# Projection weights split by contraction half, with part of the first step's low-part work moved to GpSimd and the vector queue reordered

A Trainium2 kernel in raw Bass, reviewed for correctness before it was run.

## The reference

~~~python
import numpy as np
import jax
import jax.numpy as jnp
def _softmax(x, axis=-1):
    return jax.nn.softmax(x, axis=axis)
def _gelu(x):
    return jax.nn.gelu(x, approximate=True)
def _silu(x):
    return jax.nn.silu(x)
def _sigmoid(x):
    return jax.nn.sigmoid(x)
def _layernorm(x, axis=-1, eps=1e-05):
    m = jnp.mean(x, axis=axis, keepdims=True)
    v = jnp.var(x, axis=axis, keepdims=True)
    return (x - m) / jnp.sqrt(v + eps)
def _scatter_add(tgt, idx, src, axis=0):
    return tgt.at[idx].add(src)
def _segment_sum(src, seg, n):
    return jax.ops.segment_sum(src, seg, n)
kernel_name = 'mk_gps_d1_gnn_r16_05cc9f'
def setup_inputs(seed: int=0):
    np.random.seed(seed)
    _w = jnp.asarray
    def _rec_inputs():
        import jax
        import jax.numpy as jnp
        _gk = jax.random.key(seed)
        x = -6.415e-05 + 1 * jax.random.normal(jax.random.fold_in(_gk, 1), (625, 1024), jnp.float32)
        _s = jax.random.randint(jax.random.fold_in(_gk, 2), (10000,), 0, 625, jnp.int32)
        _d = jax.random.randint(jax.random.fold_in(_gk, 3), (10000,), 0, 625, jnp.int32)
        _loop = jnp.arange(625, dtype=jnp.int32)
        src = jnp.concatenate([_s, _d, _loop])
        dst = jnp.concatenate([_d, _s, _loop])
        _o = jnp.argsort(dst, stable=True)
        src = src[_o]
        dst = dst[_o]
        return (x, src, dst)
    x, src, dst = _rec_inputs()
    def _L0_gnn_setup():
        import jax, jax.numpy as jnp
        import numpy as np
        NEG_SLOPE = 0.1
        EPS = 1e-05
        key = jax.random.key(seed)
        k1, k2, k3, k4, k5 = jax.random.split(key, 5)
        N, E, DIN, DOUT = (625, 10000, 1024, 1024)
        x = jax.random.normal(k1, (N, DIN), dtype=jnp.float32)
        W = jax.random.normal(k2, (DIN, DOUT), dtype=jnp.float32) * 0.02
        a = jax.random.normal(k3, (1, 2 * DOUT), dtype=jnp.float32) * 0.02
        src = jax.random.randint(k4, (E,), 0, N, dtype=jnp.int64)
        dst = jax.random.randint(k5, (E,), 0, N, dtype=jnp.int64)
        return {'x': x, 'W': W, 'a': a, 'src': src, 'dst': dst}
    _L0_gnn_all = _L0_gnn_setup()
    _L0_gnn_in = {k: v for k, v in _L0_gnn_all.items() if k in ('W', 'a')}
    del _L0_gnn_all
    def _L0_mix_setup():
        import jax, jax.numpy as jnp
        import numpy as np
        B, N, D, H = (4, 256, 1024, 16)
        HD = D // H
        def _kernel(x):
            return jax.nn.elu(x) + 1.0
        key = jax.random.key(seed)
        k1, k2, k3, k4 = jax.random.split(key, 4)
        x = jax.random.normal(k1, (B, N, D), dtype=jnp.float32)
        w_qkv = jax.random.normal(k2, (3 * D, D), dtype=jnp.float32) * (1.0 / np.sqrt(D))
        w_out = jax.random.normal(k3, (D, D), dtype=jnp.float32) * (1.0 / np.sqrt(D))
        b_out = jax.random.normal(k4, (D,), dtype=jnp.float32) * 0.01
        return {'x': x, 'w_qkv': w_qkv, 'w_out': w_out, 'b_out': b_out}
    _L0_mix_all = _L0_mix_setup()
    _L0_mix_in = {k: v for k, v in _L0_mix_all.items() if k in ('w_qkv', 'w_out', 'b_out')}
    del _L0_mix_all
    def _L0_ffn_setup():
        import jax, jax.numpy as jnp
        import numpy as np
        B, S, H = (4, 128, 1024)
        E, K = (8, 2)
        I_R, I_S = (4 * H, 8 * H)
        CAP_FACTOR = 1.25
        SCALE = 1.0
        key = jax.random.key(seed)
        ks = jax.random.split(key, 9)
        std = 0.02
        return {'x': jax.random.normal(ks[0], (B, S, H), jnp.float32), 'router_w': std * jax.random.normal(ks[1], (E, H), jnp.float32), 'rg': std * jax.random.normal(ks[2], (E, H, I_R), jnp.float32), 'ru': std * jax.random.normal(ks[3], (E, H, I_R), jnp.float32), 'rd': std * jax.random.normal(ks[4], (E, I_R, H), jnp.float32), 'sg': std * jax.random.normal(ks[5], (H, I_S), jnp.float32), 'su': std * jax.random.normal(ks[6], (H, I_S), jnp.float32), 'sd': std * jax.random.normal(ks[7], (I_S, H), jnp.float32)}
    _L0_ffn_all = _L0_ffn_setup()
    _L0_ffn_in = {k: v for k, v in _L0_ffn_all.items() if k in ('router_w', 'rg', 'ru', 'rd', 'sg', 'su', 'sd')}
    del _L0_ffn_all
    return {'x': x, 'src': src, 'dst': dst, 'L0_gnn_W': _L0_gnn_in['W'], 'L0_gnn_a': _L0_gnn_in['a'], 'L0_mix_w_qkv': _L0_mix_in['w_qkv'], 'L0_mix_w_out': _L0_mix_in['w_out'], 'L0_mix_b_out': _L0_mix_in['b_out'], 'L0_ffn_router_w': _L0_ffn_in['router_w'], 'L0_ffn_rg': _L0_ffn_in['rg'], 'L0_ffn_ru': _L0_ffn_in['ru'], 'L0_ffn_rd': _L0_ffn_in['rd'], 'L0_ffn_sg': _L0_ffn_in['sg'], 'L0_ffn_su': _L0_ffn_in['su'], 'L0_ffn_sd': _L0_ffn_in['sd']}
def reference(x, src, dst, L0_gnn_W, L0_gnn_a, L0_mix_w_qkv, L0_mix_w_out, L0_mix_b_out, L0_ffn_router_w, L0_ffn_rg, L0_ffn_ru, L0_ffn_rd, L0_ffn_sg, L0_ffn_su, L0_ffn_sd):
    import jax
    import jax.numpy as jnp
    def _L0_gnn_ref(x, W, a, src, dst):
        import jax, jax.numpy as jnp
        import numpy as np
        NEG_SLOPE = 0.1
        EPS = 1e-05
        N = x.shape[0]
        d = W.shape[1]
        h = x @ W
        a_l, a_r = (a[0, :d], a[0, d:])
        al = h @ a_l
        ar = h @ a_r
        e = jnp.exp(-jax.nn.leaky_relu(al[src] + ar[dst], negative_slope=NEG_SLOPE))
        rowsum = jax.ops.segment_sum(e, src, num_segments=N)
        h_prime = jax.ops.segment_sum(e[:, None] * h[dst], src, num_segments=N)
        h_prime = h_prime / (rowsum[:, None] + EPS)
        return jax.nn.elu(h_prime)
    def _L0_mix_ref(x, w_qkv, w_out, b_out):
        import jax, jax.numpy as jnp
        import numpy as np
        B, N, D, H = (4, 256, 1024, 16)
        HD = D // H
        def _kernel(x):
            return jax.nn.elu(x) + 1.0
        b, n, d = x.shape
        qkv = x @ w_qkv.T
        qkv = qkv.reshape(b, n, 3, H, HD)
        q, k, v = (qkv[:, :, 0], qkv[:, :, 1], qkv[:, :, 2])
        q = _kernel(q)
        k = _kernel(k)
        kv = jnp.einsum('bnhd,bnhm->bhdm', k, v)
        z = 1.0 / (jnp.einsum('bnhd,bhd->bnh', q, k.sum(axis=1)) + 1e-06)
        out = jnp.einsum('bnhd,bhdm,bnh->bnhm', q, kv, z)
        out = out.reshape(b, n, d)
        return out @ w_out.T + b_out
    def _L0_ffn_ref(x, router_w, rg, ru, rd, sg, su, sd):
        import jax, jax.numpy as jnp
        import numpy as np
        B, S, H = (4, 128, 1024)
        E, K = (8, 2)
        I_R, I_S = (4 * H, 8 * H)
        CAP_FACTOR = 1.25
        SCALE = 1.0
        b, s, h = x.shape
        T = b * s
        capacity = max(int(CAP_FACTOR * T / E), 1)
        xf = x.reshape(T, h)
        eps = jnp.finfo(x.dtype).eps
        xn = xf * jax.lax.rsqrt(jnp.mean(xf * xf, axis=-1, keepdims=True) + eps)
        logits = xn @ router_w.T
        probs = jax.nn.softmax(logits, axis=-1)
        topk_p, topk_i = jax.lax.top_k(probs, K)
        rw = topk_p / jnp.sum(topk_p, axis=-1, keepdims=True)
        one_hot = jax.nn.one_hot(topk_i, E, dtype=x.dtype)
        mask = one_hot.sum(1)
        wdense = (one_hot * rw[..., None]).sum(1)
        sel = mask.T.astype(bool)
        order = jnp.argsort(~sel, axis=1, stable=True)
        dispatch = order[:, :capacity]
        count = sel.sum(axis=1)
        valid = (jnp.arange(capacity)[None, :] < count[:, None]).astype(x.dtype)
        xg = xf[dispatch]
        gate = jax.nn.silu(jnp.einsum('ech,ehi->eci', xg, rg))
        up = jnp.einsum('ech,ehi->eci', xg, ru)
        eout = jnp.einsum('eci,eih->ech', gate * up, rd)
        w = jnp.take_along_axis(wdense.T, dispatch, axis=1)
        contrib = eout * (w * valid)[..., None]
        routed = jnp.zeros_like(xf).at[dispatch.reshape(-1)].add(contrib.reshape(-1, h))
        shared = jax.nn.silu(x @ sg) * (x @ su) @ sd
        return shared + SCALE * routed.reshape(b, s, h)
    xn = _layernorm(x, axis=-1)
    x = x + _L0_gnn_ref(xn, L0_gnn_W, L0_gnn_a, src, dst) + _L0_mix_ref(xn[None], L0_mix_w_qkv, L0_mix_w_out, L0_mix_b_out)[0]
    x = x + _L0_ffn_ref(_layernorm(x, axis=-1)[None], L0_ffn_router_w, L0_ffn_rg, L0_ffn_ru, L0_ffn_rd, L0_ffn_sg, L0_ffn_su, L0_ffn_sd)[0]
    return x
_drawn_inputs = setup_inputs
def setup_inputs(seed=0):
    import zlib
    import numpy as np
    out = dict(_drawn_inputs(seed))
    spreads = {}
    factors = {'L0_mix_b_out': 2.704}
    for name, (base, spread) in spreads.items():
        noise = np.random.default_rng([zlib.crc32(name.encode()), seed]).standard_normal(out[name].shape)
        drawn = base * np.exp(spread * noise) if base else spread * noise
        out[name] = jnp.asarray(drawn.astype(out[name].dtype))
    for name, factor in factors.items():
        out[name] = (out[name] * factor).astype(out[name].dtype)
    return out
~~~

## The kernel before

This version passed the check below.

Parts that the change does not touch are left out, as marked.

~~~python
from contextlib import ExitStack
import numpy as np
import concourse.bass as bass
from concourse import mybir
F32 = mybir.dt.float32
F32R = mybir.dt.float32r
BF16 = mybir.dt.bfloat16
F16 = mybir.dt.float16
I32 = mybir.dt.int32
U32 = mybir.dt.uint32
ALU = mybir.AluOpType
ACT = mybir.ActivationFunctionType
AXX = mybir.AxisListType.X
P = 128
N = 625
TP = 125
NT = N // TP
D = 1024
KT = D // P
HALF = 512
E = 8
CAP = int(1.25 * N / E)
GROWS = 112
IR = 4 * D
IS = 8 * D
NE = 20625
U16 = mybir.dt.uint16
EC = NE // P
REST = NE - P * EC
EG = 27
NG = 6
ECP = EG * NG
LOW, HIGH = 16.0, 65536.0
SC = (N + 1) // 2
HW = 314
NP2 = 2 * HW
HALVES = ((0, HW), (HW, HW))
HEADS = 16
HD = 64
PAIRS = HEADS // 2
EPS = 1e-5
RMS_EPS = float(np.finfo(np.float32).eps)
FMAX = float(np.finfo(np.float32).max)
SLOPE = 0.1
Q = 4
RING = 7
UNITS = 33
U = 35
TOGETHER = 2
RAW = 8
BLK = 30
NPROD = 7
STEPS = E * Q
USED0 = RING + 1
ONE = 1
A0, X0, R0 = 0, 2, 6
T_BANK = (A0 + 1, A0)
TB = (5, 6, 7)
TB_Y = (1, 5, 0)
GW = 256
G_K, G_V, G_Q, G_OUT = 4, 8, 12, 16
ACT_CHUNKS = (3, 5, 7, 9, 11, 13, 15, 17, 19, 21, 23, 25)
SLOTS = 7
DVE_ONEHOTS = 2 * EG - len(ACT_CHUNKS)
VW = P + 2
FE_Q = 4 * NT
TRIPLES = ((0, 3), (3, 3), (6, 2))
RANK_BANK, TOK_BANK, LG_BANK = 0, 1, 1
LATE_TOK_BANK = R0
AGG_BANK = (7, 0, 1, 2)
V_BANK = (3, 4, 1, 2, 0)
KV_BANK = (3, 4, 1)
Q_PARTS = ((0, 1), (2,), (3,), ())
Q_BANK = (7, 2, 0, 3, 4, 1)
ATT_BANK = ((4, 1, 7), (2, 0, 3))
F_A11, F_S3, F_S2, F_A12, F_S1, F_A22, F_S4 = range(NPROD)
R_A11, R_A21, R_A22, R_A12 = range(4)
FACTOR_RAW = (R_A11, R_A21, R_A21, R_A12, R_A11, R_A22, R_A12)
SUM_BEFORE = (0, 1, 2, 0, 3, 0, 4)
B11, B21, T1, B22, T2, T3, T4 = range(NPROD)
FACTOR_TOK = (B11, T3, T2, B21, T1, T4, B22)
BLK_HI = (B11, B21, B22, T1, T3, T2, T4)
BLK_LO = (B11, B21, B22, T1, T3, T2, T4)
BANKS = ((X0, X0 + 1, X0 + 2, X0 + 3), (R0, R0 + 1, X0 + 2, X0 + 3))
TO_B, TO_E7, TO_C, TO_D = 1, 2, 3, 4
SPARE = 7
class Order:
    def __init__(self, s, gate, sd, rd, a_bank, seq=tuple(range(NPROD)), banks=BANKS, paired=False):
        self.s, self.gate, self.sd, self.rd = s, gate, sd, rd
        self.a_bank, self.seq, self.banks, self.paired = a_bank, seq, banks, paired
# ... lines 91 to 105 left out
    def block(self, u):
        return u if u <= self.s else u - (NPROD - 4)
    def raw(self, u):
        if self.shared(u):
            i = self.seq[u - self.s]
# ... lines 111 to 114 left out
STEP = Order(s=0, gate=(7, 15), sd=23, rd=25, a_bank=(A0, R0))
FIRST = Order(s=0, sd=7, gate=(9, 17), rd=25, a_bank=(A0, X0), seq=(F_A11, F_A12, F_S3, F_S2, F_S1, F_A22, F_S4),
              banks=((X0, X0 + 1, X0 + 2, X0 + 3), (R0, R0 + 1, X0 + 3, X0 + 2)), paired=True)
LAST = Order(s=24, gate=(0, 8), sd=31, rd=16, a_bank=(A0, X0))
def build(nc, x, src, dst, W, a, w_qkv, w_out, b_out, router_w, rg, ru, rd, sg, su, sd, out):
    ctx = ExitStack()
    sems = {}
    def sem(name):
        if name not in sems:
            sems[name] = ctx.enter_context(nc.semaphore(name))
# ... lines 125 to 184 left out
    C = place("C", [TP, NT, SC, 2], F32)
# ... lines 186 to 229 left out
    KV = place("KV", [P, PAIRS, VW], F32)
# ... lines 231 to 267 left out
    S = [place(f"S{i}", [TP, NT, E // 2, CAP], BF16, at=at) for i, at in enumerate((eout_at, eout_at))]
# ... lines 269 to 285 left out
    PS = [ctx.enter_context(nc.psum_tensor(f"ps{b}", [P, HALF], F32)) for b in range(8)]
    y_rows = nc.dram_tensor("y_rows", [N, D], F32).ap()
    eout_d = nc.dram_tensor("eout_d", [(E + 1) * CAP, D], F32).ap()
# ... lines 289 to 315 left out
    def group_done(engine, g):
        if G_Q <= g < G_OUT:
            engine.wait_ge(sem("q_ps"), 4 * (g - G_Q + 1))
        else:
            engine.wait_ge(sem("proj"), proj_n(g, NT - 1))
    def fill_banks(n):
        return TB if n < 2 * NT else TB[:2]
    def fill_bank(n):
        return turned_y(n - YT0, True) if n >= YT0 else PS[fill_banks(n)[n % len(fill_banks(n))]]
    def tokens_part(hi, lo, n, j):
        t, half = divmod(j, 2)
        s = (slice(None), slice(4 * half, 4 * half + 4), slice(t * TP, (t + 1) * TP))
# ... lines 328 to 334 left out
    YA = [sum(1 if t != 2 or h == 0 else 2 for t in range(NT) for h in range(2)
              if 2 * t + h <= j and not (h == 0 and t > 2)) for j in range(2 * NT)]
    YD = [sum(1 for t in (2, 3, 4) if 2 * t <= j) for j in range(2 * NT)]
    def turned_y(j, whole=False):
        bank = PS[TB_Y[j % 3]]
        return bank if whole else bank[:, 0:4 * TP].rearrange("p (k n) -> p k n", k=4)
    def f32(b):
        return y_in[b][:] if b in y_in else tok_32[b][:]
    def raw_at_(q, b):
        return raw[(q * BLK + b) % RAW]
    def raw_sem(q, b):
        return sem(f"raw_in{(q * BLK + b) % RAW}")
    def raw_full(e, q, b):
        return e * (16 * Q * BLK // RAW) + 16 * ((q * BLK + b) // RAW + 1)
    def weights_part(g, i):
        ks = slice(2 * i, 2 * i + 2)
        return wT_hi[g % 2][:, ks, :], wT_lo[g % 2][:, ks, :], quarter(g)[:, ks, :]
    def quarter(g):
        return wl[g // 2 % 2][:].rearrange("p (k n) -> p k n", k=KT)[:, :, (g % 2) * GW:(g % 2 + 1) * GW]
    block = ctx.enter_context(nc.Block())
    @block.sync
    def _(sp):
        sp.dma_start(src_i[:, 0:EC], src[0:P * EC].rearrange("(p c) -> p c", p=P)).then_inc(sem("src_in"), 16)
        sp.wait_ge(sem("pad_set"), 2)
        sp.dma_start(src_i[0:REST, EC:ECP], src[P * EC:NE].rearrange("(p c) -> p c", p=REST)).then_inc(sem("src_in"), 16)
        sp.wait_ge(sem("src_in"), 32)
        sp.wait_ge(sem("dst_in"), 32)
        for t in range(NT):
            for rows in (slice(0, GROWS), slice(GROWS, TP)):
                sp.dma_start(resid[rows, t, :], x_t[t, rows]).then_inc(sem("x_in"), 16)
        for n, v in enumerate(loads):
# ... lines 366 to 369 left out
        def step(e, q, order=STEP, part=slice(None)):
# ... lines 371 to 377 left out
            for b, v in list(enumerate(blocks))[part]:
                if order is FIRST and b == SPARE:
                    sp.wait_ge(sem("lo_done"), count(e, q, U, U + order.at(F_S2) + 1))
                elif b >= RAW:
                    sp.wait_ge(sem("lo_done"), count(e, q, U, U + order.last_unit[b - RAW] + 1))
                else:
                    sp.wait_ge(sem("lo_done"), count(e, q, U, STEP.last_unit[b - RAW + BLK] + 1))
                sp.dma_start(raw_at_(q, b)[:].rearrange("p (k n) -> p k n", k=v.shape[1]),
                             v).then_inc(raw_sem(q, b), 16)
# ... lines 387 to 400 left out
        SPLIT = (slice(0, GROWS), slice(GROWS, TP))
        for t in range(NT - 1):
            sp.wait_ge(sem("sd_added"), count(E - 1, Q - 1, 2 * NT, 2 * t + 2 + ONE))
            for rows in SPLIT:
                sp.dma_start(out_t[t, rows], resid[rows, t, :]).then_inc(sem("out_stored"), 16)
        for half in range(2):
            c = slice(half * HALF, (half + 1) * HALF)
            sp.wait_ge(sem("sd_added"), count(E - 1, Q - 1, 2 * NT, 2 * (NT - 1) + half + 1 + ONE))
            for rows in SPLIT:
                sp.dma_start(out_t[NT - 1, rows, c], resid[rows, NT - 1, c]).then_inc(sem("out_stored"), 16)
        sp.wait_ge(sem("out_stored"), 2 * 16 * (NT + 1))
    @block.gpsimd
    def _(pool):
        chain = [0]
        def link(ins):
            chain[0] += 1
            ins.then_inc(sem("pool_chain"), 1)
            pool.wait_ge(sem("pool_chain"), chain[0])
        nc.gpsimd.memset(src_i[:, EC:ECP], -2).then_inc(sem("pad_set"), 1)
        nc.gpsimd.memset(dst_i[:, EC:ECP], -2).then_inc(sem("pad_set"), 1)
        nc.gpsimd.iota(iota_h[:], [[1, 640]], base=0, channel_multiplier=0,
                       allow_small_or_imprecise_dtypes=True).then_inc(sem("iota_done"), 1)
        pool.wait_ge(sem("dst_in"), 32)
        pool.dma_start(a_bc[:], a[0, :].partition_broadcast(TP)).then_inc(sem("a_in"), 16)
        pool.dma_start(rw_in[:], router_w).then_inc(sem("rw_in"), 16)
        link(nc.gpsimd.memset(tok_cur[:], 0))
        nc.gpsimd.memset(pos_u[:], 0).then_inc(sem("pos_clear"), 1)
        link(nc.gpsimd.memset(ones[:], 1.0))
        link(nc.gpsimd.affine_select(out=ident[:], in_=ones[:], pattern=[[-1, P]], compare_op=ALU.is_equal,
# ... lines 430 to 441 left out
        link(nc.gpsimd.iota(tok_b[:, :, 1], [[1, NT]], base=0, channel_multiplier=0,
                            allow_small_or_imprecise_dtypes=True))
        nc.gpsimd.memset(rwT[:].bitcast(F32), 0.0).then_inc(sem("const_done"), 1)
        pool.wait_ge(sem("rwT_lo"), 1)
        pool.dma_start(b_bc[:], b_out.partition_broadcast(TP)).then_inc(sem("b_in"), 16)
        pool.wait_ge(sem("b_in"), 16)
        pool.wait_ge(sem("xn_done"), NT)
        for t in range(NT):
            nc.gpsimd.tensor_tensor(resid[:, t, :], resid[:, t, :], b_bc[:], ALU.add).then_inc(sem("biased"), 1)
        pool.wait_ge(sem("agg_ps"), 2 * NT)
        nc.gpsimd.memset(vv[:, :, :, P:VW], 1.0).then_inc(sem("v_ones"), 1)
        pool.wait_ge(sem("tok_done"), 1)
        def gather():
            nc.gpsimd.indirect_dma_start(
                out=xg[:], out_offset=None, in_=y_rows,
                in_offset=bass.IndirectOffsetOnAxis(ap=tok_cur[:, 0:1], axis=0)).then_inc(sem("xg_in"), 16)
        link(nc.gpsimd.tensor_copy(tok_cur[0:CAP, :], tok_u[:, 0:1]))
        gather()
        pool.wait_ge(sem("tok_done"), 3)
        link(nc.gpsimd.memset(eout[:], 0.0))
        pool.sem_inc(sem("eout_clear"), 1)
        def turn_over(e):
            pool.wait_ge(sem("rd_added"), e * (2 * Q) + 2)
            pool.dma_start(eout_d[bass.ds(e * CAP, CAP), :], eout[:]).then_inc(sem("eout_stored"), 16)
            pool.wait_ge(sem("eout_stored"), e * 16 + 16)
            pool.sem_inc(sem("turns"), 1)
            nc.gpsimd.memset(eout[:], 0.0).then_inc(sem("eout_clear"), 1)
        with pool.Fori(0, E - 1) as e:
            turn_over(e)
            pool.wait_ge(sem("t_done"), e * (2 * Q) + 2 * Q)
            pool.sem_inc(sem("turns"), 1)
            nc.gpsimd.tensor_copy(tok_cur[0:CAP, :], tok_u[:, bass.ds(e + 1, 1)]).then_inc(sem("tok_copied"), 1)
            pool.wait_ge(sem("tok_copied"), e + 1)
            pool.sem_inc(sem("turns"), 1)
            gather()
        turn_over(E - 1)
        pool.wait_ge(sem("rd_added"), 2 * Q * E + 2)
        pool.dma_start(eout_d[E * CAP:(E + 1) * CAP, :], eout[:]).then_inc(sem("eout_stored"), 16)
        pool.wait_ge(sem("eout_stored"), 16 * (E + 1))
        for t in range(NT):
            for c in range(2):
                if t >= 2:
                    last = (LAST.s - 2, LAST.s - 1, LAST.s + F_S1, LAST.s + F_A22, LAST.s + F_S4,
                            LAST.s + F_S4)[2 * (t - 2) + c]
                    pool.wait_ge(sem("lo_done"), count(E - 1, Q - 1, U, U + last + 1))
                nc.gpsimd.indirect_dma_start(
                    out=got[c][t][:], out_offset=None, in_=eout_d,
# ... lines 489 to 491 left out
    def _(act):
        def count_group(gr, between):
# ... lines 494 to 507 left out
            for dt in range(NT):
                act.wait_ge(sem("count_done"), gr * NT + dt + 1)
                if dt == 0 and gr >= 2:
                    act.wait_ge(sem("counted"), 2 * (gr - 1))
                nc.scalar.copy(v_int[gr % 2][:, dt, :], PS[dt][0:TP, 0:SC]).then_inc(sem("count_out"), 1)
        def w_hi(g):
            if g % 2 == 0:
                act.wait_ge(sem(f"wl_in{g // 2}"), 16)
            if g == 1:
                act.wait_ge(sem("counted"), 2 * NG)
            if g >= 2:
                act.wait_ge(sem("proj"), proj_n(g - 2, NT - 1))
            nc.scalar.copy(wT_hi[g % 2][:], quarter(g)).then_inc(sem("w_hi"), 1)
        def first_std():
            act.wait_ge(sem("var_done"), 1)
            nc.scalar.activation(rstd[:].unsqueeze(2), mv[:, :, 1:2], ACT.Sqrt).then_inc(sem("std_done"), 1)
        def split_hi(n, part):
            act.wait_ge(sem("turned"), n + 1)
            nc.scalar.copy(part[0], part[2]).then_inc(sem("turned_hi"), 1)
        def w_part(g, i):
            if i == 0:
                act.wait_ge(sem(f"wl_in{g // 2 % 2}"), 16 * (g // 4 + 1))
                group_done(act, g - 2)
            hi, lo, w = weights_part(g, i)
            nc.scalar.copy(hi, w).then_inc(sem("w_hi"), 1)
        def feature_exp(n, parts, cols):
            act.wait_ge(sem("fm_done"), n + 1)
# ... lines 535 to 538 left out
        def factor_hi(e, q, order, i):
# ... lines 540 to 543 left out
            else:
                act.wait_ge(raw_sem(q, r), raw_full(e, q, r))
            act.wait_ge(sem("unit_used"), count(e, q, U, u + 1 - RING + USED0))
            if order is FIRST and i in (F_A22, F_S4):
                act.wait_ge(sem("sums_y"), 4)
                act.wait_ge(sem("block_lo"), 2)
            nc.scalar.copy(c_hi[u % RING][:], raw_at_(q, r)[:]).then_inc(sem("hi_done"), 1)
        act.dma_start(dst_i[:, 0:EC], dst[0:P * EC].rearrange("(p c) -> p c", p=P)).then_inc(sem("dst_in"), 16)
        act.wait_ge(sem("pad_set"), 2)
# ... lines 553 to 561 left out
        act.wait_ge(sem("const_done"), 1)
        nc.scalar.copy(rw_half(0), rw_in[:].rearrange("p (k n) -> p k n", k=KT)).then_inc(sem("rwT_hi"), 1)
        w_hi(1)
        w_hi(2)
        for half in range(2):
            for t in range(NT):
                act.wait_ge(sem("proj"), proj_n(2 * half + 1, t))
                nc.scalar.copy(h[:, t, half * HALF:(half + 1) * HALF], PS[t][0:TP, :]).then_inc(sem("h_out"), 1)
                if half == 1 and t < 4:
                    w_part(G_K, t)
# ... lines 572 to 618 left out
        def copy_y(t):
            for half in range(2):
                act.wait_ge(sem("turned"), YT0 + 2 * t + half + 1)
                ps = turned_y(2 * t + half)
                for late, cols in enumerate(y_columns(t)):
                    if cols and not (half == 0 and late):
                        b = (B11, B21, None, B22)[2 * late + half]
                        nc.scalar.copy(f32(b)[:, :, cols[0]], ps[:, :, cols[1]]).then_inc(sem("y_copied"), 1)
        for t in range(NT):
            act.wait_ge(sem("var_done"), t + 2)
# ... lines 629 to 631 left out
        def block_hi(b):
# ... lines 633 to 637 left out
            else:
                act.wait_ge(sem("sums_y"), {T1: 1, T2: 2, T3: 3, T4: 4}[b])
            nc.scalar.copy(tok_hi[b][:], f32(b)).then_inc(sem("block_hi"), 1)
        def rms_root():
            act.wait_ge(sem("rms_done"), 1)
            nc.scalar.activation(rr["r"][:, 0:NT], rr["ms"][:, 0:NT], ACT.Sqrt).then_inc(sem("rms_sqrt"), 1)
        def logits_out(hf):
            act.wait_ge(sem("lgT_ps"), hf + 1)
            o, w = HALVES[hf]
            nc.scalar.copy(lgT[:, o:o + w], PS[hf][0:2 * E, 0:w]).then_inc(sem("lgT_out"), 1)
        def softmax_exp():
            act.wait_ge(sem("lg_done"), 1)
            nc.scalar.activation(rt["pr"][:], rt["lg"][:], ACT.Exp).then_inc(sem("pr_done"), 1)
        def step(e, q, order=STEP):
            def hi(u):
                if order.shared(u):
                    return factor_hi(e, q, order, order.seq[u - order.s])
                r = order.raw(u)
                act.wait_ge(raw_sem(q, r), raw_full(e, q, r))
                act.wait_ge(sem("unit_used"), count(e, q, U, u + 1 - RING + USED0))
                nc.scalar.copy(c_hi[u % RING][:], raw_at_(q, r)[:]).then_inc(sem("hi_done"), 1 + (U - UNITS) * (u == UNITS - 1))
            def silu_routed(b):
                act.wait_ge(sem("unit_used"), count(e, q, U, order.a_end[b] + USED0))
                act.wait_ge(sem("tlo_done"), count(e, q, 2, ONE))
                nc.scalar.activation(r_h[b][:], PS[order.a_bank[b]][0:CAP, :], ACT.Silu).then_inc(sem("silu_done"), 1)
            def product_done(j, i):
# ... lines 664 to 667 left out
            def seed(j, n):
                a, c, b, d = order.banks[j]
                to = {TO_B: b, TO_C: c, TO_D: d}[n]
                product_done(j, {TO_B: F_A11, TO_C: F_S2, TO_D: F_S1}[n])
                nc.scalar.copy(PS[to][:, 0:HW], PS[a][:, 0:HW]).then_inc(sem("seeded"), 1)
            def keep_e7(j):
                product_done(j, F_S3)
                nc.scalar.copy(s_up[:, j, 0:HW], PS[order.banks[j][3]][:, 0:HW]).then_inc(sem("seeded"), 1)
            def silu_shared(j, hf):
                product_done(j, (F_A12, F_S4)[hf])
                if order is FIRST and j == 0 and hf == 0:
                    act.wait_ge(sem("y_stored"), 2 * 16 * NT)
                nc.scalar.activation(s_gate[:, j, hf * HW:(hf + 1) * HW], PS[order.banks[j][2 + hf]][:, 0:HW],
                                     ACT.Silu).then_inc(sem("silu_done"), 1)
            def shared_seeds(j, *between):
                for f, n in zip((lambda: seed(j, TO_B), lambda: keep_e7(j), lambda: seed(j, TO_C),
                                 lambda: silu_shared(j, 0), lambda: seed(j, TO_D), lambda: silu_shared(j, 1)),
                                between + ((),) * 6):
                    f()
                    for u in n:
                        hi(u)
            def turned_hi(b):
                act.wait_ge(sem("t_done"), count(e, q, 2, b + 1))
                nc.scalar.copy(hT_hi[:, b * 4 * CAP:(b + 1) * 4 * CAP],
                               PS[T_BANK[b]][:, 0:4 * CAP]).then_inc(sem("thi_done"), 1)
            def tokens_hi(half):
                act.wait_ge(sem("xgT_ps"), e * 2 + (half + 1))
                nc.scalar.copy(xgT_hi[:, half * 4 * CAP:(half + 1) * 4 * CAP],
                               PS[A0 + half][:, 0:4 * CAP]).then_inc(sem("xg_hi"), 1)
            if order is LAST:
                for u in range(15):
                    hi(u)
                silu_routed(0)
                for u in range(15, 19):
                    hi(u)
                turned_hi(0)
# ... lines 704 to 790 left out
    def _(dve):
# ... lines 792 to 796 left out
        V = nc.vector
# ... lines 798 to 809 left out
        def add_digits(gr, part):
            if part == 0:
                dve.wait_ge(sem("count_out"), gr * NT + NT)
            ts = slice(0, 3) if part == 0 else slice(3, NT)
            v = v_int[gr % 2][:].bitcast(U16).rearrange("p t (c two) -> p t c two", two=2)[:, ts]
            if gr == 0:
                V.tensor_copy(C[:, ts], v).then_inc(sem("counted"), 1)
            else:
                dve.wait_ge(sem("counted"), 2 * gr - 1 + part)
                V.tensor_tensor(C[:, ts], C[:, ts], v, ALU.add).then_inc(sem("counted"), 1)
        def w_lo(g):
            dve.wait_ge(sem("w_hi"), g + 1)
            V.tensor_tensor(wT_lo[g % 2][:], quarter(g), wT_hi[g % 2][:].bitcast(F32),
                            ALU.subtract).then_inc(sem("w_lo"), 1)
        def count_group(gr, between):
            for c in range(EG):
                col = gr * EG + c
                slot_free(dve, gr, c)
                V.tensor_scalar(oh_d[slot(gr, c)][:, 0:626], iota_h[:, 0:626], dst_f[:, col:col + 1], None,
                                ALU.is_equal).then_inc(sem("onehot"), 1)
                if c not in ACT_CHUNKS:
                    V.tensor_scalar(oh_s[slot(gr, c)][:, 0:314], iota_h[:, 0:314], src_f[:, col:col + 1],
                                    dig_f[:, col:col + 1], ALU.is_equal, ALU.mult).then_inc(sem("onehot"), 1)
                if c in between:
                    between[c]()
# ... lines 835 to 869 left out
        def first_sums():
            ra, rc, rd_, rb = [raw_at_(0, FIRST.b0 + r)[:] for r in (R_A11, R_A21, R_A22, R_A12)]
            rs = raw_at_(0, SPARE)[:]
            for r in (R_A21, R_A22):
                dve.wait_ge(raw_sem(0, r), raw_full(0, 0, r))
            V.tensor_tensor(rc, ra, rc, ALU.subtract).then_inc(sem("sums"), 1)
            dve.wait_ge(sem("sums"), 1)
            V.tensor_tensor(rs, rd_, rc, ALU.subtract).then_inc(sem("sums"), 1)
            dve.wait_ge(sem("sums"), 2)
            dve.wait_ge(sem("lo_done"), U + 2)
            V.tensor_tensor(ra, rs, ra, ALU.add).then_inc(sem("sums"), 1)
            V.tensor_tensor(rb, rb, rs, ALU.subtract).then_inc(sem("sums"), 1)
        def factor_sum(e, q, order, i):
            b11, b21, b22, b12 = [order.b0 + r for r in (R_A11, R_A21, R_A22, R_A12)]
# ... lines 884 to 888 left out
            elif i == F_S2:
                dve.wait_ge(raw_sem(q, b22), raw_full(e, q, b22))
                dve.wait_ge(sem("lo_done"), count(e, q, U, U + order.s + F_S3 + 1))
                ins = V.tensor_tensor(rc, rd_, rc, ALU.subtract)
            elif i == F_S1:
# ... lines 894 to 1056 left out
        def residual_add(half, t):
            dve.wait_ge(sem("proj"), proj_n(G_OUT + 2 * half + 1, t))
            r = resid[:, t, half * HALF:(half + 1) * HALF]
            V.tensor_tensor(r, PS[t][0:TP, :], r, ALU.add).then_inc(sem("o_out"), 1)
# ... lines 1061 to 1084 left out
        def block_sum(n, to, a, b):
            dve.wait_ge(sem("sums_y"), n - 1)
            V.tensor_tensor(f32(to), f32(a), f32(b), ALU.subtract).then_inc(sem("sums_y"), 1)
        def block_lo(b):
            dve.wait_ge(sem("block_hi"), BLK_HI.index(b) + 1)
            if b not in y_in:
                dve.wait_ge(sem("sums_y"), {B22: 2, T1: 2, T3: 3, T2: 4, T4: 4}[b])
            V.tensor_tensor(tok_lo[b][:], f32(b), tok_hi[b][:].bitcast(F32), ALU.subtract).then_inc(sem("block_lo"), 1)
        def mean_squares():
            link(V.tensor_tensor(rr["ms"][:, 0:NT], rstd[:], rstd[:], ALU.mult))
            link(V.tensor_tensor(rr["ms"][:, 0:NT], rr["ms"][:, 0:NT], mv[:, :, 1], ALU.mult))
            V.tensor_scalar(rr["ms"][:, 0:NT], rr["ms"][:, 0:NT], RMS_EPS, None, ALU.add).then_inc(sem("rms_done"), 1)
        for t in (2, 3, 4):
            dve.wait_ge(sem("turned"), YT0 + 2 * t + 1)
            if t == 2:
                V.memset(f32(B22)[:, :, N - HW:HW], 0.0).then_inc(sem("pad"), 1)
            dve.wait_ge(sem("y_copied"), YA[4])
            cols, part = y_columns(t)[1]
            V.tensor_tensor(f32(T1)[:, :, cols], turned_y(2 * t)[:, :, part], f32(B11)[:, :, cols],
                            ALU.subtract).then_inc(sem("T1_part"), 1)
            if t == 2:
                mean_squares()
            if t == 3:
                block_lo(B11)
        V.tensor_scalar(f32(T1)[:, :, N - HW:HW], f32(B11)[:, :, N - HW:HW], -1.0, None,
# ... lines 1110 to 1115 left out
        T = rt
# ... lines 1117 to 1119 left out
        def choose():
# ... lines 1121 to 1127 left out
            link(V.tensor_reduce(rr["mx"][:, 0:NT], T["lg"][:], AXX, ALU.max))
            V.tensor_tensor(T["lg"][:], T["lg"][:], wide(rr["mx"]), ALU.subtract).then_inc(sem("lg_done"), 1)
        def choose_two():
            dve.wait_ge(sem("pr_done"), 1)
# ... lines 1132 to 1166 left out
        def slot_tokens(part, es):
# ... lines 1168 to 1172 left out
            V.tensor_copy(tok_u[:, es], slot_tok[:, es]).then_inc(sem("tok_done"), 1)
        def kept():
            dve.wait_ge(sem("S_done"), 2)
            dve.wait_ge(sem("pos_clear"), 1)
            link(V.tensor_scalar(T["keep"][:], T["rank"][:], float(CAP), None, ALU.is_lt))
            link(V.tensor_scalar(T["slot"][:], T["rank"][:], float(CAP - 1), None, ALU.min))
            link(V.tensor_tensor(T["slot"][:], T["slot"][:], iotaslot[:].unsqueeze(1).to_broadcast(bc), ALU.add))
        def choice_row(choice):
            for c, (oh, kv_, ps_) in ((choice, (("oh1", "k1", "p1"), ("oh2", "k2", "p2"))[choice]),):
                link(V.tensor_tensor(T["t1"][:], T[oh][:], T["keep"][:], ALU.mult))
                link(V.tensor_reduce(rr[kv_][:, 0:NT], T["t1"][:], AXX, ALU.add))
                link(V.tensor_tensor(T["t2"][:], T[oh][:], T["slot"][:], ALU.mult))
                link(V.tensor_reduce(rr[ps_][:, 0:NT], T["t2"][:], AXX, ALU.add))
                link(V.tensor_copy(pos_u[0:TP, c, 0:NT], rr[ps_][:, 0:NT]))
                link(V.tensor_tensor(rr[kv_][:, 0:NT], rr[kv_][:, 0:NT], rr["den"][:, 0:NT], ALU.mult))
                link(V.tensor_tensor(wts[:, c, 0:NT], rr[kv_][:, 0:NT], T["v8"][:, :, c], ALU.mult))
        dve.sem_inc(sem("rd_added"), 2)
        def routed_add(used, cleared):
            dve.wait_ge(sem("unit_used"), used)
            dve.wait_ge(sem("eout_clear"), cleared)
            for half in range(2):
                r = eout[:, half * HALF:(half + 1) * HALF]
                V.tensor_tensor(r, PS[R0 + half][0:CAP, :], r, ALU.add).then_inc(sem("rd_added"), 1)
        def choice_add(t, c):
            dve.wait_ge(sem(f"g_in{c}_{t}"), 16)
            link(V.scalar_tensor_tensor(out=resid[:, t, :], in0=got[c][t][0:TP, :], scalar=wts[:, c, t:t + 1],
                                        in1=resid[:, t, :], op0=ALU.mult, op1=ALU.add))
        def step(e, q, order=STEP):
            def lo(u):
                if order.shared(u):
                    return factor_lo(e, q, order, order.seq[u - order.s])
                r = order.raw(u)
                dve.wait_ge(sem("hi_done"), count(e, q, U, u + 1))
                V.tensor_tensor(c_lo[u % RING][:], raw_at_(q, r)[:], c_hi[u % RING][:].bitcast(F32),
                                ALU.subtract).then_inc(sem("lo_done"), 1 + (U - UNITS) * (u == UNITS - 1))
            def sums(i):
                factor_sum(e, q, order, i)
            def factors(between=None):
# ... lines 1211 to 1213 left out
                sums(F_S2)
                dve.wait_ge(sem("lo_done"), count(e, q, U, U + order.s + F_A11 + 1))
                sums(F_S1)
                lo(order.s + F_S2)
# ... lines 1218 to 1223 left out
                lo(order.s + F_S4)
            def routed_inner(b):
                dve.wait_ge(sem("silu_done"), count(e, q, 6, order.silu_r + b + 1))
                V.tensor_tensor(r_h[b][:], PS[order.a_bank[b] + 1][0:CAP, :], r_h[b][:], ALU.mult).then_inc(sem("h_done"), 1)
            def shared_up(j):
                a, c, b, d = order.banks[j]
# ... lines 1230 to 1234 left out
                if order is FIRST and j == 0:
                    dve.wait_ge(sem("y_stored"), 2 * 16 * NT)
                V.tensor_tensor(s_up[:, j, HW:NP2], PS[a][:, 0:HW], s_up[:, j, 0:HW], ALU.add).then_inc(sem("s_up"), 1)
                dve.wait_ge(sem("s_up"), count(e, q, 4, 2 * j + 1 + ONE))
                V.tensor_tensor(s_up[:, j, 0:HW], PS[c][:, 0:HW], s_up[:, j, 0:HW], ALU.add).then_inc(sem("s_up"), 1)
            def shared_inner(j):
                dve.wait_ge(sem("silu_done"), count(e, q, 6, order.silus(j, 1)))
                dve.wait_ge(sem("s_up"), count(e, q, 4, 2 * j + 2 + ONE))
                V.tensor_tensor(s_up[:, j, :], s_up[:, j, :], s_gate[:, j, :], ALU.mult).then_inc(sem("sh_mult"), 1)
                dve.wait_ge(sem("sh_mult"), count(e, q, 2, j + 1 + ONE))
                V.tensor_copy(sh_hi[:, j, :], s_up[:, j, :]).then_inc(sem("sh_hi_done"), 1)
                dve.wait_ge(sem("sh_hi_done"), count(e, q, 2, j + 1))
                V.tensor_tensor(sh_lo[:, j, :], s_up[:, j, :], sh_hi[:, j, :].bitcast(F32),
                                ALU.subtract).then_inc(sem("sh_ready"), 1)
            def turned_lo(b):
                s = slice(b * 4 * CAP, (b + 1) * 4 * CAP)
                dve.wait_ge(sem("thi_done"), count(e, q, 2, b + 1))
                V.tensor_tensor(hT_lo[:, s], PS[T_BANK[b]][:, 0:4 * CAP], hT_hi[:, s].bitcast(F32),
                                ALU.subtract).then_inc(sem("tlo_done"), 1)
            def tokens_lo(half):
                s = slice(half * 4 * CAP, (half + 1) * 4 * CAP)
# ... lines 1256 to 1258 left out
            def shared_add(n):
                t, half = divmod(n, 2)
                r = resid[:, t, half * HALF:(half + 1) * HALF]
                dve.wait_ge(sem("sd_done"), count(e, q, 2 * NT, n + 1))
                V.tensor_tensor(r, PS[X0 + n % 4][0:TP, :], r, ALU.add).then_inc(sem("sd_added"), 1)
            cleared = e + (1 if q == 0 else 2)
            if order is LAST:
# ... lines 1266 to 1296 left out
            if order is FIRST:
# ... lines 1298 to 1318 left out
                slot_tokens(1, slice(0, 1))
                shared_inner(1)
                for n in range(0, 8):
                    if n % 2 == 0:
                        lo(9 + n // 2)
                    shared_add(n)
                lo(13)
                tokens_lo(0)
                tokens_lo(1)
                shared_add(8)
                shared_add(9)
                for u in range(14, 23):
                    lo(u)
                    if u == 14:
                        more_slots(0)
                    if u == 16:
                        slot_tokens(2, slice(1, E // 2))
                        more_slots(1)
                    if u == 20:
                        slot_tokens(3, slice(E // 2, E))
                        kept()
                    if u > 20:
                        choice_row(u - 21)
                routed_inner(0)
                for u in range(23, 27):
                    lo(u)
                turned_lo(0)
                for u in range(27, 31):
                    lo(u)
                routed_inner(1)
                lo(31)
                turned_lo(1)
                lo(32)
                return
            factors()
            routed_add(count(e, q, U, USED0), cleared)
            shared_up(0)
# ... lines 1356 to 1368 left out
                lo(u)
            for n in range(2 * NT):
                shared_add(n)
                if n < 3:
                    lo(27 + n)
                if n == 3:
                    routed_inner(1)
                if n == 4:
                    turned_lo(0)
            turned_lo(1)
            for u in range(30, 33):
                lo(u)
        for name in ("h_done", "sh_mult", "sh_ready", "s_up", "tlo_done", "sd_added"):
            dve.sem_inc(sem(name), ONE)
        for q in range(Q):
            step(0, q, FIRST if q == 0 else STEP)
        for e in range(1, E - 1):
            for q in range(Q):
                step(e, q)
        for q in range(Q):
            step(E - 1, q, LAST if q == Q - 1 else STEP)
    @block.tensor
    def _(pe):
        MM = nc.tensor.matmul
        TR = nc.tensor.transpose
        def count_group(gr):
            def chunk_ready(c):
                pe.wait_ge(sem("onehot"), gr * DVE_ONEHOTS + 2 * (c + 1) - sum(a <= c for a in ACT_CHUNKS))
                if c in ACT_CHUNKS:
                    pe.wait_ge(sem("onehot_act"), gr * len(ACT_CHUNKS) + ACT_CHUNKS.index(c) + 1)
            def count_chunk(c, dt):
                m = MM(PS[dt][0:TP, 0:SC], oh_d[slot(gr, c)][:, dt * TP:(dt + 1) * TP], oh_s[slot(gr, c)][:, 0:SC],
# ... lines 1401 to 1417 left out
            count_group(gr)
        def turn_tokens(n, src_, j):
            if n >= len(fill_banks(n)):
                pe.wait_ge(sem("turned_lo"), n + 1 - len(fill_banks(n)))
            for k in range(4):
                c = (4 * (j % 2) + k) * P
                m = TR(fill_bank(n)[:, k * TP:(k + 1) * TP], src_[:, c:c + P], ident[0:TP, 0:TP])
            m.then_inc(sem("turned"), 1)
        def group_ready(g):
            pe.wait_ge(sem("w_lo"), w_parts(g, 3))
        def project(g, t, l_hi, l_lo, bank):
            ts = slice(t * TP, (t + 1) * TP)
            ps = PS[bank][0:TP, (g % 2) * GW:(g % 2 + 1) * GW]
            for k in range(KT):
                MM(ps, l_hi[:, k, ts], wT_hi[g % 2][:, k, :], start=(k == 0), stop=False)
                MM(ps, l_hi[:, k, ts], wT_lo[g % 2][:, k, :], start=False, stop=False)
                m = MM(ps, l_lo[:, k, ts], wT_hi[g % 2][:, k, :], start=False, stop=(k == KT - 1))
            m.then_inc(sem("proj"), 1)
        pe.wait_ge(sem("const_done"), 1)
        for j in range(2 * NT):
            pe.wait_ge(sem("xn_done"), j // 2 + 1)
            turn_tokens(j, xn[:, j // 2, :], j)
        pe.wait_ge(sem("count_out"), NG * NT)
        for g in range(G_K):
            group_ready(g)
            for t in range(NT):
                if g == 0:
                    pe.wait_ge(sem("turned_lo"), 2 * t + 2)
                if g == 2:
# ... lines 1447 to 1779 left out
_INS = ["x", "src", "dst", "L0_gnn_W", "L0_gnn_a", "L0_mix_w_qkv", "L0_mix_w_out", "L0_mix_b_out",
# ... lines 1781 to 1787 left out
def kernel(**inputs):
# ... lines 1789 to 1794 left out
    for name in _INS:
        v = _np.ascontiguousarray(laid_out(name, _np.asarray(inputs[name])))
        arrays[f"in_{name}"] = v
        args.append(nc.dram_tensor(f"in_{name}", v.shape, _mybir.dt.from_np(v.dtype), kind="ExternalInput").ap())
    res = nc.dram_tensor("out_0", (N, D), _mybir.dt.float32, kind="ExternalOutput").ap()
# ... lines 1800 to 1803 left out
~~~

## The change

The h, K, V and output projections now take weight groups that are halves of the contraction at the full 512-column width. Each bank is accumulated across an even and an odd group, so the matmuls are fewer and wider. In the first FFN step, GpSimd computes the low parts of units 15, 18 and 21 to relieve VectorE, and VectorE passes their completion on through `lo_done`. The routed inner product moves ahead of the choice rows, with a new `chosen` semaphore holding back the overwrite of `hT_hi`. The constant semaphore offsets are raised earlier, where VectorE is waiting anyway.

~~~diff
--- before.py
+++ after.py
@@ -66,8 +66,9 @@
 FE_Q = 4 * NT
 TRIPLES = ((0, 3), (3, 3), (6, 2))
 RANK_BANK, TOK_BANK, LG_BANK = 0, 1, 1
 LATE_TOK_BANK = R0
+POOL_LO = (15, 18, 21)
 AGG_BANK = (7, 0, 1, 2)
 V_BANK = (3, 4, 1, 2, 0)
 KV_BANK = (3, 4, 1)
 Q_PARTS = ((0, 1), (2,), (3,), ())
@@ -347,11 +348,18 @@
     def raw_full(e, q, b):
         return e * (16 * Q * BLK // RAW) + 16 * ((q * BLK + b) // RAW + 1)
     def weights_part(g, i):
         ks = slice(2 * i, 2 * i + 2)
-        return wT_hi[g % 2][:, ks, :], wT_lo[g % 2][:, ks, :], quarter(g)[:, ks, :]
+        if by_columns(g):
+            return wT_hi[g % 2][:, ks, :], wT_lo[g % 2][:, ks, :], quarter(g)[:, ks, :]
+        return flat(wT_hi[g % 2])[:, i, :], flat(wT_lo[g % 2])[:, i, :], quarter(g)[:, i, :]
+    def by_columns(g):
+        return G_Q <= g < G_OUT
+    def flat(buf):
+        return buf[:].rearrange("p (k two) n -> p k (two n)", two=2)
     def quarter(g):
-        return wl[g // 2 % 2][:].rearrange("p (k n) -> p k n", k=KT)[:, :, (g % 2) * GW:(g % 2 + 1) * GW]
+        w = wl[g // 2 % 2][:].rearrange("p (k n) -> p k n", k=KT)
+        return w[:, :, (g % 2) * GW:(g % 2 + 1) * GW] if by_columns(g) else w[:, g % 2 * 4:g % 2 * 4 + 4, :]
     block = ctx.enter_context(nc.Block())
     @block.sync
     def _(sp):
         sp.dma_start(src_i[:, 0:EC], src[0:P * EC].rearrange("(p c) -> p c", p=P)).then_inc(sem("src_in"), 16)
@@ -456,8 +464,12 @@
                 out=xg[:], out_offset=None, in_=y_rows,
                 in_offset=bass.IndirectOffsetOnAxis(ap=tok_cur[:, 0:1], axis=0)).then_inc(sem("xg_in"), 16)
         link(nc.gpsimd.tensor_copy(tok_cur[0:CAP, :], tok_u[:, 0:1]))
         gather()
+        for u in POOL_LO:
+            pool.wait_ge(sem("hi_done"), count(0, 0, U, u + 1))
+            nc.gpsimd.tensor_tensor(c_lo[u % RING][:], raw_at_(0, FIRST.raw(u))[:], c_hi[u % RING][:].bitcast(F32),
+                                    ALU.subtract).then_inc(sem("pool_lo"), 1)
         pool.wait_ge(sem("tok_done"), 3)
         link(nc.gpsimd.memset(eout[:], 0.0))
         pool.sem_inc(sem("eout_clear"), 1)
         def turn_over(e):
@@ -516,9 +528,9 @@
             if g == 1:
                 act.wait_ge(sem("counted"), 2 * NG)
             if g >= 2:
                 act.wait_ge(sem("proj"), proj_n(g - 2, NT - 1))
-            nc.scalar.copy(wT_hi[g % 2][:], quarter(g)).then_inc(sem("w_hi"), 1)
+            nc.scalar.copy(flat(wT_hi[g % 2]), quarter(g)).then_inc(sem("w_hi"), 1)
         def first_std():
             act.wait_ge(sem("var_done"), 1)
             nc.scalar.activation(rstd[:].unsqueeze(2), mv[:, :, 1:2], ACT.Sqrt).then_inc(sem("std_done"), 1)
         def split_hi(n, part):
@@ -687,8 +699,10 @@
                     for u in n:
                         hi(u)
             def turned_hi(b):
                 act.wait_ge(sem("t_done"), count(e, q, 2, b + 1))
+                if order is FIRST:
+                    act.wait_ge(sem("chosen"), 1)
                 nc.scalar.copy(hT_hi[:, b * 4 * CAP:(b + 1) * 4 * CAP],
                                PS[T_BANK[b]][:, 0:4 * CAP]).then_inc(sem("thi_done"), 1)
             def tokens_hi(half):
                 act.wait_ge(sem("xgT_ps"), e * 2 + (half + 1))
@@ -818,9 +832,9 @@
                 dve.wait_ge(sem("counted"), 2 * gr - 1 + part)
                 V.tensor_tensor(C[:, ts], C[:, ts], v, ALU.add).then_inc(sem("counted"), 1)
         def w_lo(g):
             dve.wait_ge(sem("w_hi"), g + 1)
-            V.tensor_tensor(wT_lo[g % 2][:], quarter(g), wT_hi[g % 2][:].bitcast(F32),
+            V.tensor_tensor(flat(wT_lo[g % 2]), quarter(g), flat(wT_hi[g % 2]).bitcast(F32),
                             ALU.subtract).then_inc(sem("w_lo"), 1)
         def count_group(gr, between):
             for c in range(EG):
                 col = gr * EG + c
@@ -1093,8 +1107,11 @@
         def mean_squares():
             link(V.tensor_tensor(rr["ms"][:, 0:NT], rstd[:], rstd[:], ALU.mult))
             link(V.tensor_tensor(rr["ms"][:, 0:NT], rr["ms"][:, 0:NT], mv[:, :, 1], ALU.mult))
             V.tensor_scalar(rr["ms"][:, 0:NT], rr["ms"][:, 0:NT], RMS_EPS, None, ALU.add).then_inc(sem("rms_done"), 1)
+        dve.sem_inc(sem("rd_added"), 2)
+        for name in ("h_done", "sh_mult", "sh_ready", "s_up", "tlo_done", "sd_added"):
+            dve.sem_inc(sem(name), ONE)
         for t in (2, 3, 4):
             dve.wait_ge(sem("turned"), YT0 + 2 * t + 1)
             if t == 2:
                 V.memset(f32(B22)[:, :, N - HW:HW], 0.0).then_inc(sem("pad"), 1)
@@ -1185,9 +1202,8 @@
                 link(V.tensor_reduce(rr[ps_][:, 0:NT], T["t2"][:], AXX, ALU.add))
                 link(V.tensor_copy(pos_u[0:TP, c, 0:NT], rr[ps_][:, 0:NT]))
                 link(V.tensor_tensor(rr[kv_][:, 0:NT], rr[kv_][:, 0:NT], rr["den"][:, 0:NT], ALU.mult))
                 link(V.tensor_tensor(wts[:, c, 0:NT], rr[kv_][:, 0:NT], T["v8"][:, :, c], ALU.mult))
-        dve.sem_inc(sem("rd_added"), 2)
         def routed_add(used, cleared):
             dve.wait_ge(sem("unit_used"), used)
             dve.wait_ge(sem("eout_clear"), cleared)
             for half in range(2):
@@ -1327,21 +1343,27 @@
                 tokens_lo(1)
                 shared_add(8)
                 shared_add(9)
                 for u in range(14, 23):
-                    lo(u)
+                    if u in POOL_LO:
+                        dve.wait_ge(sem("pool_lo"), POOL_LO.index(u) + 1)
+                        dve.sem_inc(sem("lo_done"), 1)
+                    else:
+                        lo(u)
                     if u == 14:
                         more_slots(0)
                     if u == 16:
                         slot_tokens(2, slice(1, E // 2))
                         more_slots(1)
                     if u == 20:
                         slot_tokens(3, slice(E // 2, E))
-                        kept()
-                    if u > 20:
-                        choice_row(u - 21)
-                routed_inner(0)
-                for u in range(23, 27):
+                        routed_inner(0)
+                kept()
+                choice_row(0)
+                lo(23)
+                choice_row(1)
+                dve.sem_inc(sem("chosen"), 1)
+                for u in range(24, 27):
                     lo(u)
                 turned_lo(0)
                 for u in range(27, 31):
                     lo(u)
@@ -1377,10 +1399,8 @@
                     turned_lo(0)
             turned_lo(1)
             for u in range(30, 33):
                 lo(u)
-        for name in ("h_done", "sh_mult", "sh_ready", "s_up", "tlo_done", "sd_added"):
-            dve.sem_inc(sem(name), ONE)
         for q in range(Q):
             step(0, q, FIRST if q == 0 else STEP)
         for e in range(1, E - 1):
             for q in range(Q):
@@ -1426,13 +1446,15 @@
         def group_ready(g):
             pe.wait_ge(sem("w_lo"), w_parts(g, 3))
         def project(g, t, l_hi, l_lo, bank):
             ts = slice(t * TP, (t + 1) * TP)
-            ps = PS[bank][0:TP, (g % 2) * GW:(g % 2 + 1) * GW]
-            for k in range(KT):
-                MM(ps, l_hi[:, k, ts], wT_hi[g % 2][:, k, :], start=(k == 0), stop=False)
-                MM(ps, l_hi[:, k, ts], wT_lo[g % 2][:, k, :], start=False, stop=False)
-                m = MM(ps, l_lo[:, k, ts], wT_hi[g % 2][:, k, :], start=False, stop=(k == KT - 1))
+            ps = PS[bank][0:TP, :]
+            hi, lo = flat(wT_hi[g % 2]), flat(wT_lo[g % 2])
+            for i in range(4):
+                k = g % 2 * 4 + i
+                MM(ps, l_hi[:, k, ts], hi[:, i, :], start=(k == 0), stop=False)
+                MM(ps, l_hi[:, k, ts], lo[:, i, :], start=False, stop=False)
+                m = MM(ps, l_lo[:, k, ts], hi[:, i, :], start=False, stop=(k == KT - 1))
             m.then_inc(sem("proj"), 1)
         pe.wait_ge(sem("const_done"), 1)
         for j in range(2 * NT):
             pe.wait_ge(sem("xn_done"), j // 2 + 1)
~~~

## The check

The check is the build for the chip, then a run in the instruction-level simulator with its race detector on. The run must end, and the outputs must be finite and agree with the reference within bounds. The ways it can end:

A. it passes
B. a data race: two accesses to the same memory (SBUF, PSUM or DRAM) that nothing orders, a PSUM bank conflict among them
C. a semaphore race: a wait that different increments can meet, or an increment or clear that is not ordered with a wait and can change what the wait sees
D. deadlock or hang: instructions wait on each other for ever, whether the build finds the cycle, the simulator stops, or the run times out
E. NaN or inf turns up in an output or on the way
F. wrong values: finite, but they differ from the reference by more than the check allows
G. a read of memory that was never written or still holds another tile's data, or an access out of bounds
H. the build refuses the kernel: no space, an operand or instruction that the hardware rules do not allow, or a check of the builder such as low-precision accumulation
I. the chip stops the program with an error

## The review, before the run

**`lo_done`, least trusted.** Until now the visible first-step increments of this semaphore rode on VectorE instructions, as in `V.tensor_tensor(c_lo[...]...).then_inc(sem("lo_done"), ...)`. These complete in order, so a count names a unit. For `POOL_LO` units, VectorE now runs `dve.wait_ge(sem("pool_lo"), ...)` and then a bare `dve.sem_inc(sem("lo_done"), 1)`.

A bare increment belongs to the sequencer. The Trainium skill's PSUM page says such an instruction waits only for earlier engine instructions to be dispatched, not completed.

Unit 18 shows the exposure. At u=17 the loop issues `lo(17)` and nothing after it. At u=18 it waits for `pool_lo >= 2` and increments.

- `pool_lo >= 2` means GpSimd finished unit 18, which needed `hi_done >= 19`.
- `hi(18)` needs its raw block 15, and unit 11 used (18+1-7 = 12 units).
- Block 15's load needs the low part of unit 10, the last user of block 7.
- None of these waits for `lo(17)`.

The increment for 18 can therefore land before the one attached to `lo(17)`. Leaving out the constant offset U, the count is 17 after unit 16. The value 18, meant as "unit 17 is ready", can be supplied by either increment.

Two consumers then lose their ordering. PE may read `c_lo[17 % 7]`, slot 3, before it is written. SP may reload raw slot 6 (block 22 over block 14) while `lo(17)` still reads it.

Elsewhere the code avoids this. `link(nc.gpsimd.memset(eout[:], 0.0))` waits before `pool.sem_inc(sem("eout_clear"), 1)`, and `chosen` follows a linked `choice_row(1)`. Unit 15 follows `more_slots(0)` and unit 21 follows `slot_tokens(3, ...)`. Hidden waits there may cover both; nothing covers 18.

**GpSimd operands.** `hi_done >= u+1` carries the raw arrival and the release of the ring slot through ScalarE, as it does for VectorE. Slots 1, 4 and 0 are right for 15, 18 and 21. An F32R output on GpSimd is a small build doubt.

**Deadlock.** GpSimd reaches its loop after `tok_done >= 1`, which `slot_tokens(1, ...)` supplies earlier. It needs hi(15), hi(18) and hi(21); the last needs unit 14 used, whose low part VectorE has already issued. `tok_done` 3 comes at u=20, before VectorE waits for `pool_lo` 3. `routed_inner(0)` at u=20 needs units up to 16, all issued. `chosen` needs hi(23), which should precede `turned_hi(0)` on ScalarE, though that list is not shown.

**`hT_hi` against the choice rows.** The new `act.wait_ge(sem("chosen"), 1)` replaces the order that came from the old place of `routed_inner(0)`. `choice_row` links every operation, so that `sem_inc` is sound.

**Offsets raised earlier.** `rd_added` and the `ONE` increments still precede all engine increments of those semaphores. Totals are unchanged. A buffer whose first use relied on the later position is possible but not visible.

**Projection layout.** `flat` turns [P, 8, 256] into [P, 4, 512]. `quarter(g)` gives k-tiles 0–3 or 4–7, and `k = g % 2 * 4 + i` matches on the token side. `start=(k == 0)` falls only in the even group and `stop` in the odd one, so the bank accumulates eight tiles. The output is 512 fp32, exactly one bank.

`h` waits for `proj_n(2 * half + 1, t)` and `residual_add` for the odd group, so neither sees a partial sum. Q stays by columns through `by_columns`. The K and V readers are not shown; one that waits on an even group would read half a sum.

**Numerics.** The products and the hi/lo split are the same; only the instruction width changes.

Chances: A 25%, B 14%, C 48%, D 3%, E 0.5%, F 5%, G 1%, H 3%, I 0.5%.

Forecast: C

## The result

The version failed with a semaphore race.

~~~text
SemaphoreRace: DVE (I-5843) increments semaphore 108:lo_done from 50 to 51 and is not ordered after SP (I-318)'s wait for it >= 50, which can be met by DVE (I-5839) (incremented it to 50) and also by this update: on hardware the wait may pass after either.
~~~

## The repair

A later version passed the same check. Against the failing version:

~~~diff
--- before.py
+++ after.py
@@ -1340,33 +1340,35 @@
                     shared_add(n)
                 lo(13)
                 tokens_lo(0)
                 tokens_lo(1)
                 shared_add(8)
                 shared_add(9)
                 for u in range(14, 23):
                     if u in POOL_LO:
                         dve.wait_ge(sem("pool_lo"), POOL_LO.index(u) + 1)
+                        dve.wait_ge(sem("lo_done"), count(e, q, U, U + u))
                         dve.sem_inc(sem("lo_done"), 1)
                     else:
                         lo(u)
                     if u == 14:
                         more_slots(0)
                     if u == 16:
                         slot_tokens(2, slice(1, E // 2))
                         more_slots(1)
                     if u == 20:
                         slot_tokens(3, slice(E // 2, E))
                         routed_inner(0)
                 kept()
                 choice_row(0)
                 lo(23)
                 choice_row(1)
+                dve.wait_ge(sem("dve_chain"), chain[0])
                 dve.sem_inc(sem("chosen"), 1)
                 for u in range(24, 27):
                     lo(u)
                 turned_lo(0)
                 for u in range(27, 31):
                     lo(u)
                 routed_inner(1)
                 lo(31)
                 turned_lo(1)
~~~

## Which parts matter

Each of these was run through the same check:

- only the part of the repair at lines 1349 to 1349 (from `dve.sem_inc(sem("lo_done"), 1)`) of the failing version: passed the check
- only the part of the repair at lines 1364 to 1364 (from `dve.sem_inc(sem("chosen"), 1)`) of the failing version: failed with a semaphore race, as before

## Why

**Which units the message names.** In the first step the printed waits on `lo_done` for that step's own units carry an offset of `U` = 35. For example, `first_sums` waits for `U + 2`, and SP waits for `count(e, q, U, U + order.last_unit[b - RAW] + 1)`. Each unit before the last adds one, so after unit u the value is 35 + u + 1.

The value 50 means unit 14 is done, and 51 means unit 15 is done. The increment to 50 is therefore the one attached to `lo(14)`. The increment from 50 to 51 belongs to unit 15, the first member of `POOL_LO = (15, 18, 21)`. SP's wait for 50 asks for a last unit of 14. If this is the wait printed in SP's `step`, and `raw`, whose end is left out, follows the printed return of `block`, unit 14 uses block 11 and SP is about to load block 19. Blocks 11 and 19 share raw buffer 3 (modulo `RAW` = 8).

**The fault.** Unit 15 no longer runs on VectorE. VectorE runs these two lines instead:

- `dve.wait_ge(sem("pool_lo"), POOL_LO.index(u) + 1)`
- `dve.sem_inc(sem("lo_done"), 1)`

The increment of `lo(14)` rides on an engine instruction and fires when that instruction completes. The bare `sem_inc` is run by the sequencer. The Trainium skill's page "PSUM — Partial Sum Buffer" says that the sequencer waits only for earlier instructions to be dispatched.

The wait on `pool_lo` does not close the gap:

- GpSimd's unit 15 needs `hi_done` for 16 units.
- `hi(15)` needs its raw block and 15 + 1 − 7 = 9 units used.
- By `block`, unit 15 uses block 12. Block 12 replaces block 4, whose unit is 7.
- Nothing in this chain waits for `lo(14)` to complete.

So the bare increment can land while `lo(14)` is in flight, with the semaphore at 49. It then lifts the value to 50 and SP's wait passes. This is the tool's complaint: the wait for 50 can be met by the increment of `lo(14)` or by the bare one. `more_slots(0)` stands between them in code order. Its body is left out, and the run shows that it did not supply the missing order.

**The repair.** The added line `dve.wait_ge(sem("lo_done"), count(e, q, U, U + u))` makes VectorE wait for 50 at u = 15, for 53 at u = 18 and for 56 at u = 21. Each value is reached only when the preceding unit's low part has completed. After it, 51 means that units 14 and 15 are both done.

Applied alone, this line passed the check. It is a cure, because it creates the order that the count stands for.

The other added line, `dve.wait_ge(sem("dve_chain"), chain[0])` before `chosen`, failed as before when applied alone. It has no part in this fault, and the check passed without it. VectorE's `link` is left out, so whether that wait is redundant or orders something real is not settled.

The wider projection, `by_columns`, the earlier offset increments and the `hT_hi` wait play no part in the reported race.

**Not settled.** The message names only unit 15. Units 18 and 21 have the same form, and the repair line covers all three. No run shows whether either would be reported alone. Dropping the bare increments, renumbering the `lo_done` counts and having consumers wait on `pool_lo` for these units would be another repair (not run). Waiting on `pool_lo` while keeping the bare increments would leave SP's wait for 50 ambiguous.

## On a chip

It could do harm on a chip: if the bare increment lands first, SP may reload the raw buffer that `lo(14)` is still reading, and any reader counting on that value may take `c_lo` before it is written. This rests on the skill's PSUM page for sequencer increments and on the printed SP wait. The width of the window cannot be told from the printed code, and no chip run is shown.

## The review in hindsight

The review forecast the right letter for the right cause. The deciding step was to separate the two kinds of increment: "A bare increment belongs to the sequencer." It then followed the `pool_lo` chain backwards and found that nothing in it waits for VectorE's preceding `lo`.

The site differs. The review placed the exposure at unit 18 and wrote "Hidden waits there may cover both; nothing covers 18." The tool named the pair of unit 14 and unit 15. The body of `more_slots` is left out, so the review could not have known that it gives no cover, and it did hedge. Still, the same backward chain for unit 15 (9 units used, block 12 over block 4, unit 7) shows no dependence of `pool_lo` on `lo(14)` in the printed lines. Unit 15 could have been listed as exposed unless `more_slots(0)` waits, which is what the review's hedge amounts to.

Its view that `chosen` was sound agrees with the runs: the extra wait there was not needed for the check to pass.

## What to carry to other kernels

When work moves to another engine and the old engine only forwards its completion with a bare semaphore increment, check what that increment is ordered after. A count names a finished unit only if every earlier increment has landed first. An increment attached to an engine instruction fires at completion, while a bare one may fire when earlier engine instructions have only been dispatched. Before the bare increment, wait for the count that the preceding attached increment produces, as well as for the other engine's signal.
